# A change to a kernel

A Trainium2 kernel in raw Bass. Each change is traced through the code before it is run; then its result is given, and at the end why.

## The inputs

From the reference program:

~~~python
kernel_name = 'mk_seq_postln_d1_jaxref_r8_0a2040'
~~~

The reference program's inputs, by name, type and shape:

~~~text
L0_attn_x: float32 [8, 512, 128]
L0_attn_wq: float32 [128, 128]
L0_attn_w_down: float32 [128, 64]
L0_attn_wk_up: float32 [64, 128]
L0_attn_wv_up: float32 [64, 128]
L0_attn_wo: float32 [128, 128]
L0_ffn_norm_weight: float32 [128]
L0_ffn_router_w: float32 [8, 128]
L0_ffn_sw1: float32 [128, 512]
L0_ffn_sb1: float32 [512]
L0_ffn_sw2: float32 [512, 128]
L0_ffn_sb2: float32 [128]
L0_ffn_ew1: float32 [8, 128, 512]
L0_ffn_eb1: float32 [8, 512]
L0_ffn_ew2: float32 [8, 512, 128]
L0_ffn_eb2: float32 [8, 128]
~~~

## The kernel

This version passes the check below. Parts that the changes do not touch are left out, as marked.

~~~python
from contextlib import ExitStack
import numpy as np
import concourse.bass as bass
from concourse import mybir
F32 = mybir.dt.float32
BF16 = mybir.dt.bfloat16
F32R = mybir.dt.float32r
U32 = mybir.dt.uint32
ACT = mybir.ActivationFunctionType
ALU = mybir.AluOpType
AXIS_X = mybir.AxisListType.X
P = 128
N_HEAD = 16
PAGE = 32
ROPE_THETA = 10000.0
TOPK = 2
LN_EPS = 1e-5
RMS_EPS = 1e-8
TOPK_EPS = 1e-6
HALF = 64
PARTS = 3
TERMS = [(0, 1), (1, 0), (0, 0), (2, 0), (0, 2), (1, 1)]
COPIES = [[slice(0, 5, 2), slice(1, 6, 4), slice(3, 4)], [slice(1, 4), slice(0, 6, 5), slice(4, 5)]]
MASK_BIG = -1.0e38
class Engine:
    def __init__(self, engine):
        self.engine, self.past = engine, {}
    def wait_ge(self, sem, value):
        if value > self.past.get(sem.name, 0):
            self.past[sem.name] = value
            self.engine.wait_ge(sem, value)
def due(starts, step, offset=0):
    of = lambda b: offset if isinstance(offset, int) else offset[max(0, b + 3 - len(starts))]
    return [b for b, first in starts.items() if first + of(b) == step]
def build(nc, x, xT_in, wq2, w_downT, wkv_up, wo, norm_weight, router_wT, sw1, sw2, sb2, b1T_in,
          ew1, ew2, eb2, rope_cos, rope_sin, stack_rows, identb_in, ident_in,
          before_in, prior_in, region_in, thresholds_in, upto_in, tile_index_in, token_in, out):
    B, T, E = x.shape
    L = w_downT.shape[0]
    D = E // N_HEAD
    NE, _, H = ew1.shape
    assert E == P and D == 8 and T == 512
    QT = T // P
    NT = B * QT
    HT = H // P
    NP = N_HEAD // 2
    GH = 4
    NG = N_HEAD // GH
    PPB = P // PAGE
    N_MASK = QT * (PPB - 1)
    ROWS_CONST = PARTS + N_MASK
    ROW_TERM = PARTS
    ROW_MASK = ROW_TERM + D * len(TERMS)
    DEPTH = ROW_MASK + N_MASK
    assert DEPTH <= HALF
    SCALE = 1.0 / float(np.sqrt(D))
    VW = 32
    PAIR = 2 * D
    SLOTS = 10
    LAG = 34
    NSTACK = 3
    FT = 2 * P
    ROWS = NT * P + FT
    N_TILES = NT * P * TOPK // FT + NE - 1
    MAX_E_TILES = NT * P // FT
    NPROB = 12
    N_SHARED = NT // 2
    FINAL = [(b, b + 2) for b in range(0, B - 2, 2)] + [(B - 2, B - 1), (B - 1, B)]
    ROW_W = E + 4
    GROUPS = B * NG
    PER_B = NG * SLOTS
    PER_H = PER_B // 2
    STEPS = GROUPS * SLOTS + LAG + 10
    PROJECT = [{b: PER_B * b - (63 if b else 51) for b in range(B)}, {b: PER_B * b - (63 if b else 90) for b in range(B)}]
    FOLD = PROJECT[1][0] + 6
    FIRST = FOLD
    LOADS = [{b: PER_B * b - (23 if b else 32) for b in range(B)}, {b: PER_B * b - (23 if b else 51) for b in range(B)}]
    TOKENS = {b: PER_B * b + 64 for b in range(B)}
    WEIGHTS = {f: PER_B * 7 + (4 if f < 3 else 24 if f in (3, NE) else 44) for f in range(NE + 1)}
    MAXIMA = {(b, half): PER_B * b + PER_H * (half + 1) for b in range(B) for half in range(2)}
    VALUES = {b: PER_B * b + 12 for b in range(B)}
    FINISH = {b: PER_B * (b + 2) for b in range(B)}
    SPLIT = {f: STEPS + 7 * f + (2 if f else -6) for f in range(NE + 1)}
    SHARED = {m: STEPS + 7 * m for m in range(N_SHARED)}
    PLAIN, COS, SWAPPED, SIN = (0, 12), (2, 14), (2, 15), (4, 17)
    ROPE, HIGH, REST1, MID, LOW, STORE = (5, 19), (8, 23), (10, 25), (11, 26), (12, 27), (18, 38)
    HEADS, SHARES_OF = ((4, 4, 0), (6, 6, 1)), (8, 8, 2)
    ATTN_T, ATTN_T_OUT, WO, ADD = (14, 14, 5), (16, 16, 6), (24, 24, 12), (26, 26, 13)
    STATS, AGGR, NORM, XN = ((27, 27, 14), (28, 28, 14)), (30, 30, 15), (46, 46, 16), (55, 55, 17)
    XN_T, XN_T_OUT, XN_LO = (66, 60, 40), (68, 61, 41), (84, 66, 43)
    ROUTER, GATE, TOKEN = (76, 66, 47), (77, 67, 48), (73, 62, 45)
    SIGMOID, ABOVE, EQUAL = ((83, 68, 49), (84, 68, 49)), (85, 69, 50), (86, 69, 50)
    TIES, SUM, ORDER, CHOOSE = (87, 70, 51), (89, 70, 51), (90, 71, 52), (91, 71, 52)
    PICK, SHARES, RANK = ((92, 72, 53), (93, 72, 53)), ((94, 73, 54), (95, 73, 54)), (96, 74, 55)
    AHEAD, ROWS_OF, ROW, META = (98, 75, 56), ((102, 76, 57), (103, 76, 57)), (104, 77, 58), (105, 77, 58)
    SCATTER = [(106 + 2 * n, 80 + 4 * n, 59 + 2 * n) for n in range(TOPK * QT)]
    PLAN = FINISH[B - 1] + META[2] + 1
    LAST = SHARED[N_SHARED - 1] + 10
# ... lines 99 to 139 left out
    with ctx:
        def sb(name, shape, dt=F32, side="left"):
            return ctx.enter_context(nc.sbuf_tensor(name, shape, dt, side=side))
        def sem(name):
            return ctx.enter_context(nc.semaphore(name))
        psum = ctx.enter_context(nc.psum_tensor("psum", [P, 8, 512], F32))
        EXP_BANKS, MAX_BANKS, PV_BANK, MISC_BANKS = (0, 1, 2), (3, 4), 5, (6, 7)
        x_tok = sb("x_tok", [P, NT, E])
        ident = sb("ident", [P, P])
        ident_bf = sb("ident_bf", [P, P], BF16)
        wq_sb = sb("wq_sb", [P, 2, E])
        wkv_sb = sb("wkv_sb", [P, 3, E])
        wo_sb = sb("wo_sb", [P, E])
        nw_col = sb("nw_col", [P, 1])
        rwT_raw, rwT = sb("rwT_raw", [P, NE]), sb("rwT", [P, NE])
        b1T = sb("b1T", [P, (NE + 1) * HT])
        b2_rows = sb("b2_rows", [P, NE + 1, E])
        token = sb("token", [P, NT])
        pad = sb("pad", [P, FT // P, ROW_W])
        spill = sb("spill", [P, 3, FT // P])
        prior, ones = sb("prior", [P, P], BF16), sb("ones", [P, P], BF16)
        region = sb("region", [P, NE])
        filled = sb("filled", [P, NE])
        thresholds = sb("thresholds", [P, NE, MAX_E_TILES])
# ... lines 164 to 166 left out
        minus_half = sb("minus_half", [P, 2 * QT])
        before = sb("before", [P, NE, NE], BF16)
        W = H + HT * E
        Q_WORDS = K_WORDS = NP * T // 2
        S_WORDS = Q_WORDS + K_WORDS
        recycled = sb("recycled", [P, max(2 * S_WORDS, (NE + 1) * W)])
        w_sb = recycled[:, 0:(NE + 1) * W].rearrange("p (f w) -> p f w", w=W)
        FIRST_FFNS = S_WORDS // W
# ... lines 175 to 184 left out
        xn = [sb(f"xn{i}", [P, QT, ROW_W]) for i in range(3)]
# ... lines 186 to 197 left out
        def asb(name, shape, dt=F32):
            return att.enter_context(nc.sbuf_tensor(name, shape, dt))
# ... lines 200 to 206 left out
        V_BLOCK = GH * VW + PAIR
# ... lines 208 to 242 left out
        f_stats = sb("f_stats", [P, 2, QT, 6])
        f_moments = sb("f_moments", [P, NT, 2])
        f_rstd = sb("f_rstd", [P, NT])
        f_shift = sb("f_shift", [P, NT])
        y_pair = recycled[:, 0:B * TOPK * QT * E].rearrange("p (b k q e) -> p b k q e", b=B, k=TOPK, q=QT)
        scr_qk = nc.dram_tensor("scr_qk", [B, 2, 2, len(TERMS), HALF, T], BF16, kind="Internal").ap()
        xs_dram = nc.dram_tensor("xs_dram", [NE * ROWS + FT, ROW_W], F32, kind="Internal").ap()
        ys_dram = nc.dram_tensor("ys_dram", [TOPK * NT * P + 3 * FT, E], F32, kind="Internal").ap()
        scr_m = nc.dram_tensor("scr_m", [B, 2, PARTS * N_HEAD // 2, T], BF16, kind="Internal").ap()
# ... lines 252 to 274 left out
        s_regend, s_pad, s_padtile, s_token = sem("region_end"), sem("pad"), sem("pad_tile"), sem("token")
        s_spill = sem("spill")
        s_xs = [sem(f"xs_in{i}") for i in range(3)]
        s_ys = [sem(f"ys_out{i}") for i in range(3)]
        s_turn, s_xhi, s_xlo, s_w1, s_w2 = (sem(n) for n in ("x_turned", "x_hi", "x_lo", "w1", "w2"))
        s_hid, s_g, s_o, s_y = sem("hid"), sem("g"), sem("o"), sem("y")
        s_meta, s_ready = sem("y_meta"), sem("y_ready")
        s_bias, s_ysum, s_comb = sem("bias"), sem("y_sum"), sem("combined")
        s_yin = [sem(f"y_in{b}") for b in range(B)]
        s_fvar, s_frstd, s_final, s_out = sem("f_var"), sem("f_rstd"), sem("final"), sem("out")
        pe, act, dve, pool, sp = (Engine(e) for e in (nc.tensor, nc.scalar, nc.vector, nc.gpsimd, nc.sync))
        N_LATE = 16 * 14
        N_ROWS = 16 * 6
        N_STORE = 16 * 2 * PARTS
        def pool_did(*key):
            return s_pool, pooled[key] + 1
        def first_did(job, s):
            return s_first, 4 * (1 - s) + ("rope", "rest1", "mid", "low").index(job) + 1
        def spare_bank(key):
            return psum[:, MISC_BANKS[spare[key] % 2], :]
        def full(key):
            return s_full[spare[key] % 2], spare[key] // 2 + 1
        def freed(key):
            return s_free[spare[key] % 2], spare[key] // 2 + 1
        def bank_before(key):
            return s_free[spare[key] % 2], spare[key] // 2
        def load_of(b, half):
            return 16 * (6, 4)[half] * (b // NSTACK + 1)
        def maxima_of(b, half):
            return 32 * (2 * (b // NSTACK) + half + 1)
        def probs_at(G, s):
            return (G * SLOTS + s) % NPROB
        PV_PIECES = [(0, 0, 2 * P), (0, 2 * P, T), (1, P, 5 * P // 2), (1, 5 * P // 2, T), (3, 3 * P, T), (2, 2 * P, T)]
        def pv_of_slot(G, s):
            return 6 * G + (2 if s < GH else 5 if s < 2 * GH else 6)
        def exp_plan(g, s):
            if s < GH:
                return [(g * GH + (s ^ 1), 0, 0)]
            if s < 2 * GH:
                return [(g * GH + (s - GH ^ 1), 1, 0), (g * GH + (s - GH ^ 1), 3, 3 * P)]
            return [(g * GH + (2 * GH + 1 - s) + 2 * i, 2, 2 * P * i) for i in range(2)]
        def max_plan(g, s):
            if s < GH:
                return [(g * GH + s, 3, 0)]
            if s < 2 * GH:
                return [(g * GH + s - GH, 2, 0), (g * GH + s - GH, 0, 3 * P)]
            return [(g * GH + (s - 2 * GH) + 2 * i, 1, 2 * P * i) for i in range(2)]
        def scores_at(step):
            return (*divmod(step - LAG, SLOTS), *divmod(step, SLOTS))
        pair_of = lambda m: slice(2 * m, 2 * m + 2)
        rows_of = lambda dram, first: dram[bass.ds(first, FT), :].rearrange("(j p) e -> p j e", p=P)
        def after_attention(engine):
            engine.wait_ge(*full(("rank", B - 1)))
            engine.wait_ge(*freed(("router", B - 1)))
            engine.wait_ge(s_rows, B)
            engine.wait_ge(*pool_did("xn_lo", B - 1))
            engine.wait_ge(s_outT, GROUPS // 2)
        def sync_program():
            dma = nc.sync.dma_start
            def load_xT(b):
                dma(xT[b % NSTACK][:, :], xT_in[b]).then_inc(s_xT[b % NSTACK], 16)
            def place_rows(i):
                bf = lambda s, first, n: (stack_rows[s, first:first + n, :].bitcast(BF16).unsqueeze(1)
                                          .broadcast_to([n, NP, T]))
                for hp in range(2):
                    r = HALF * hp
                    dma(k_stack[i][r:r + PARTS, :, :], bf(1, 0, PARTS)).then_inc(s_rows_in[i], 16)
                    dma(k_stack[i][r + ROW_MASK:r + DEPTH, :, :], bf(1, PARTS, N_MASK)).then_inc(s_rows_in[i], 16)
                    dma(q_stack[i][r + ROW_MASK:r + DEPTH, :, :], bf(0, PARTS, N_MASK)).then_inc(s_rows_in[i], 16)
            def load_first_rows(b):
                i = b % NSTACK
                if b >= NSTACK:
                    sp.wait_ge(s_exp_full, PER_B * (b - NSTACK + 1))
                for hp in range(2):
                    dma(q_stack[i][HALF * hp:HALF * hp + PARTS, :, :],
                        stack_rows[0, 0:PARTS, :].bitcast(BF16).unsqueeze(1).broadcast_to([PARTS, NP, T])
                        ).then_inc(s_stack[0][i], 16)
            def load_stack(b, s, half):
                i = b % NSTACK
                heads = slice(half * NP // 2, (half + 1) * NP // 2)
                sp.wait_ge(s_store[s], N_STORE * (b + 1))
                for hp in range(2):
                    r = HALF * hp + ROW_TERM
                    dma((q_stack, k_stack)[s][i][r:r + D * len(TERMS), heads, :],
                        scr_qk[b, s, hp].rearrange("n (d j) t -> (n d) j t", d=D)[:, heads, :]
                        ).then_inc(s_stack[half][i], 16)
            def load_weights(f):
                w1, w2 = (sw1, sw2) if f == 0 else (ew1[f - 1], ew2[f - 1])
                dma(w_sb[:, f, 0:H], w1).then_inc(s_weights, 16)
                dma(w_sb[:, f, H:W].rearrange("p (t o) -> p t o", o=E),
                    w2.rearrange("(t p) o -> p t o", p=P)).then_inc(s_weights, 16)
# ... lines 366 to 374 left out
            for step in range(FIRST, LAST):
                for b, half in due(MAXIMA, step, 3):
                    sp.wait_ge(*freed(("maxima", b, half)))
                    dma(scr_m[b, half], mT[half][:, :]).then_inc(s_mst[half], 16)
                    sp.wait_ge(s_mst[half], 16 * (b + 1))
                    sp.wait_ge(s_max, PER_B * b + PER_H * (half + 1))
                    for hp in range(2):
                        dma(q_stack[b % NSTACK][HALF * hp:HALF * hp + PARTS, 4 * half:4 * half + 4, :],
                            scr_m[b, half].rearrange("(c j h) t -> h c j t", c=PARTS, h=2)[hp]
                            ).then_inc(s_mld[b % NSTACK], 16)
                for s in range(2):
                    for b in due(PROJECT[s], step, STORE[s]):
                        for c, job in enumerate(("high", "mid", "low")):
                            if c == 0:
                                sp.wait_ge(s_high[s], b + 1)
                            else:
                                sp.wait_ge(*pool_did(job, b, s) if b else first_did(job, s))
                            for hp in range(2):
                                rows = slice(HALF * hp, HALF * (hp + 1))
# ... lines 394 to 403 left out
                for b in due(VALUES, step, 2):
                    if b + NSTACK < B:
                        sp.wait_ge(*full(("values", b)))
                        load_xT(b + NSTACK)
                if step == LOADS[0][0] + 1:
                    place_rows(1)
                    load_xT(2)
                if step == PER_H + 5:
                    dma(ident[:, :], ident_in).then_inc(s_late, 16)
                    for dst, src in ((wo_sb[:, :], wo), (nw_col[:, :], norm_weight.rearrange("(p a) -> p a", a=1)),
                                     (rwT_raw[:, :], router_wT), (b1T[:, :], b1T_in),
                                     (b2_rows[:, 0, :],
                                      sb2.rearrange("(a n) -> a n", a=1).broadcast_to([P, E])),
                                     (b2_rows[:, 1:, :], eb2.unsqueeze(0).broadcast_to([P, NE, E])),
                                     (token[:, :], token_in), (before[:, :, :], before_in.bitcast(BF16)),
                                     (prior[:, :], prior_in.bitcast(BF16)), (region[:, :], region_in),
                                     (thresholds[:, :, :], thresholds_in), (upto[:, :, :], upto_in),
                                     (tile_index[:, :, :], tile_index_in)):
                        dma(dst, src).then_inc(s_late, 16)
                if step == PER_B + 5:
                    place_rows(2)
# ... lines 425 to 427 left out
                for f, first in WEIGHTS.items():
                    if step == first:
                        sp.wait_ge(s_exp_full, PER_B * (B - 1 if FIRST_FFNS <= f < 2 * FIRST_FFNS else B - 2))
                        load_weights(f)
            sp.wait_ge(s_padtile, 1)
            dma(rows_of(xs_dram, NE * ROWS), pad[:, :, :]).then_inc(s_pad, 16)
            sp.wait_ge(s_regend, 1)
            for e_ in range(NE):
                first = nc.sync.value_load(region_end[0:1, e_:e_ + 1], min_val=0, max_val=NE * ROWS - FT)
                dma(rows_of(xs_dram, first), pad[:, :, :]).then_inc(s_pad, 16)
            after_attention(sp)
            for u in range(N_TILES):
                sp.wait_ge(s_table, 1)
                row = nc.sync.value_load(table[0:1, 1, u:u + 1], min_val=0, max_val=NE * ROWS)
                sp.wait_ge(s_pad, 16 * (NE + 1))
                for i in range(3):
                    sp.wait_ge(s_scatter[i], 16 * TOPK * QT * len(range(i, B, 3)))
                sp.wait_ge(s_turn, u - 2)
                sp.wait_ge(s_meta, 5 * (u - 2))
                dma(x_in[u % 3][:, :, :], rows_of(xs_dram, row)).then_inc(s_xs[u % 3], 16)
            for r in range(3):
                sp.wait_ge(s_ys[r], 16 * 2 * len(range(r, N_TILES, 3)))
            sp.wait_ge(s_o, N_SHARED + N_TILES)
            sp.wait_ge(s_w2, N_TILES)
            sp.wait_ge(s_wlo, NE + 1)
            for b in range(B):
                for k in range(TOPK):
                    first = k * NT * P + b * T
                    dma(y_pair[:, b, k, :, :],
                        ys_dram[first:first + T, :].rearrange("(q p) e -> p q e", p=P)).then_inc(s_yin[b], 16)
            out_v = out.rearrange("b (q p) e -> b p q e", p=P)
            for b in range(B):
                sp.wait_ge(s_final, QT * (b + 1))
                dma(out_v[b], x_tok[:, b * QT:(b + 1) * QT, :]).then_inc(s_out, 16)
            sp.wait_ge(s_out, 16 * B)
        def tensor_program():
            mm, turn = nc.tensor.matmul, nc.tensor.transpose
            def exp_scores(G, s, i):
                b, g = divmod(G, NG)
# ... lines 467 to 514 left out
            def hidden(n, w, xh, xl):
                for i in range(2):
                    bank = psum[:, (2 * n + i) % 4, :]
                    pe.wait_ge(s_g, 2 * (n - 2) + i + 1)
                    for c in range(2):
                        at = slice((2 * i + c) * P, (2 * i + c + 1) * P)
                        dst = bank[:, c * FT:(c + 1) * FT]
                        mm(dst, w[:, 0, at], xh, start=True, stop=False)
                        mm(dst, w[:, 0, at], xl, start=False, stop=False)
                        ins = mm(dst, w[:, 1, at], xh, start=False, stop=True)
                    ins.then_inc(s_hid, 1)
            def project_out(n, w2):
                bank = psum[:, 4 + n % 2, :]
                pe.wait_ge(s_g, 2 * n + 2)
                pe.wait_ge(s_y, n - 1)
                for j in range(2):
                    for t4 in range(HT):
                        ins = mm(bank[:, j * P:(j + 1) * P], g_f[n % 2][:, t4, j * P:(j + 1) * P], w2[:, t4, :],
                                 start=(t4 == 0), stop=(t4 == HT - 1))
                ins.then_inc(s_o, 1)
# ... lines 535 to 646 left out
            for i in range(-1, N_TILES + 1):
                if i + 1 < N_TILES:
                    u = i + 1
                    bank = psum[:, 6 + u % 2, :]
                    pe.wait_ge(s_xs[u % 3], 16 * (u // 3 + 1))
                    pe.wait_ge(s_xlo, u - 1)
                    turn(bank[:, 0:P], x_in[u % 3][:, 0, 0:E], ident[:, :])
                    turn(bank[:, P:2 * P], x_in[u % 3][:, 1, 0:E], ident[:, :]).then_inc(s_turn, 1)
                if 0 <= i < N_TILES:
                    pe.wait_ge(s_xlo, i + 1)
                    pe.wait_ge(s_w1, i + 1)
                    hidden(N_SHARED + i, w1_cur[i % 2], x_hi[i % 2][:, :], x_lo[i % 2][:, :])
                if 0 <= i - 1:
                    pe.wait_ge(s_w2, i)
                    project_out(N_SHARED + i - 1, w2_cur[(i - 1) % 2])
        def scalar_program():
            activate = nc.scalar.activation
            def relu(n, bias):
                for t4 in range(HT):
                    k, c = divmod(t4, 2)
                    act.wait_ge(s_hid, 2 * n + k + 1)
                    act.wait_ge(s_o, n - 1)
                    ins = activate(g_f[n % 2][:, t4, :], psum[:, (2 * n + k) % 4, c * FT:(c + 1) * FT],
                                   ACT.Relu, bias=bias(t4))
                    if c == 1:
                        ins.then_inc(s_g, 1)
            for step in range(FIRST, LAST):
                X, sx, M, s = scores_at(step)
# ... lines 675 to 681 left out
                if sx == 4 and 1 <= X <= GROUPS and X % 2 == 0:
                    b, a = divmod(X // 2 - 1, 2)
                    act.wait_ge(s_pv, 6 * X)
                    if b >= 1:
                        act.wait_ge(*full(("heads", b - 1, 1)))
                    activate(outT[:, a, :], psum[:, PV_BANK, :], ACT.Copy).then_inc(s_outT, 1)
                for b, half in due(MAXIMA, step, 3):
                    act.wait_ge(*full(("maxima", b, half)))
# ... lines 690 to 693 left out
                for b in due(VALUES, step, 2):
# ... lines 695 to 697 left out
                    activate(v_of[b % 2][:, :, :, :, 0:D],
                             spare_bank(("values", b)).rearrange("p (q b i d) -> p q b i d", q=2 * QT, b=2, d=D),
                             ACT.Copy).then_inc(freed(("values", b))[0], 1)
                if step == FOLD + 1:
                    act.wait_ge(*full(("fold", 0)))
                    activate(wkv_sb[:, :, :].rearrange("p k e -> p (k e)"), spare_bank(("fold", 0))[:, 0:3 * E], ACT.Copy
                             ).then_inc(freed(("fold", 0))[0], 1)
                for s_ in range(2):
                    for b in due(PROJECT[s_], step, SIN[s_]):
                        if b == 0:
                            continue
                        act.wait_ge(*full(("swapped", b, s_)))
                        act.wait_ge(*pool_did("rest1", b - 1, s_) if b != 1 else first_did("rest1", s_))
                        activate(turned[s_][:, :], spare_bank(("swapped", b, s_)), ACT.Copy
                                 ).then_inc(freed(("swapped", b, s_))[0], 1)
                    for b in due(PROJECT[s_], step, HIGH[s_]):
                        act.wait_ge(*pool_did("rope", b, s_) if b else first_did("rope", s_))
                        act.wait_ge(s_store[s_], N_STORE * b)
                        activate(parts[s_][:, 0, :], turned[s_][:, :], ACT.Copy).then_inc(s_high[s_], 1)
                for b in due(FINISH, step, ATTN_T_OUT):
                    act.wait_ge(*full(("attnT", b)))
                    if b >= 1:
                        act.wait_ge(*full(("wo", b - 1)))
                    activate(attnT[:, :], spare_bank(("attnT", b)), ACT.Copy).then_inc(freed(("attnT", b))[0], 1)
                for b in due(FINISH, step, XN_T_OUT):
                    act.wait_ge(*full(("xnT", b)))
                    if b >= 1:
                        act.wait_ge(*pool_did("xn_lo", b - 1))
                    activate(xnT[:, :], spare_bank(("xnT", b)), ACT.Copy)
                    activate(xnT_hi[:, b * QT:(b + 1) * QT, :].rearrange("p q t -> p (q t)"),
                             spare_bank(("xnT", b)), ACT.Copy).then_inc(freed(("xnT", b))[0], 1)
                for b in due(FINISH, step, TOKEN):
                    act.wait_ge(s_late, N_LATE)
                    act.wait_ge(s_scatter[b % 3], 16 * TOPK * QT * (b // 3))
                    activate(xn[b % 3][:, :, E + 1], token[:, b * QT:(b + 1) * QT], ACT.Copy).then_inc(s_token, 1)
                for b in due(FINISH, step, GATE):
                    act.wait_ge(*full(("router", b)))
                    if b:
                        act.wait_ge(s_route, 19 * (b - 1) + 10)
                    activate(gate[:, :, :].rearrange("p q n -> p (q n)"),
                             spare_bank(("router", b))[:, 0:QT * NE], ACT.Exp, scale=-1.0
                             ).then_inc(freed(("router", b))[0], 1)
                for f in due(SPLIT, step):
# ... lines 741 to 745 left out
                    for s_ in range(2):
                        act.wait_ge(s_store[s_], N_STORE * B)
                    activate(w1_split[:, f, 0, :], w_sb[:, f, 0:H], ACT.Copy, scale=nw_col[:, 0:1]).then_inc(s_whi, 1)
                for m in due(SHARED, step, 1):
                    relu(m, lambda t4: b1T[:, t4:t4 + 1])
            after_attention(act)
            act.wait_ge(s_table, 1)
            for i in range(-1, N_TILES):
                if i + 1 < N_TILES:
                    u = i + 1
                    act.wait_ge(s_turn, u + 1)
                    act.wait_ge(s_hid, 2 * (N_SHARED + u - 1))
                    activate(x_hi[u % 2][:, :], psum[:, 6 + u % 2, 0:FT], ACT.Copy).then_inc(s_xhi, 1)
                if 0 <= i:
                    expert = nc.scalar.value_load(table[0:1, 0, i:i + 1], min_val=0, max_val=NE - 1)
                    relu(N_SHARED + i, lambda t4: b1T[:, bass.ds((expert + 1) * HT + t4, 1)])
            for b in range(B):
                act.wait_ge(s_frstd, 2 * [first <= b < last for first, last in FINAL].index(True) + 2)
                for t in range(b * QT, (b + 1) * QT):
                    activate(x_tok[:, t, :], x_tok[:, t, :], ACT.Identity, bias=f_shift[:, t:t + 1],
                             scale=f_rstd[:, t:t + 1]).then_inc(s_final, 1)
        def vector_program():
            v = nc.vector
            def plan_tiles():
                dve.wait_ge(*pool_did("xn_lo", B - 1))
                dve.wait_ge(s_outT, GROUPS // 2)
                dve.wait_ge(*freed(("rank", B - 1)))
                v.tensor_copy(region_end[:, :], filled[:, :]).then_inc(s_regend, 1)
                v.tensor_tensor(cum[:, :], filled[:, :], region[:, :], ALU.subtract).then_inc(s_plan, 1)
                dve.wait_ge(s_plan, 1)
                v.tensor_tensor(over[:, :, :], cum[:, :].unsqueeze(2).broadcast_to([P, NE, MAX_E_TILES]),
                                thresholds[:, :, :], ALU.is_gt).then_inc(s_plan, 1)
                dve.wait_ge(s_plan, 2)
                v.tensor_reduce(n_tiles[:, :], over[:, :, :], AXIS_X, ALU.add).then_inc(s_plan, 1)
                dve.wait_ge(s_plan, 3)
                v.tensor_tensor(cum_all[:, :, :], n_tiles[:, :].unsqueeze(1).broadcast_to([P, NE, NE]),
                                upto[:, :, :], ALU.mult).then_inc(s_plan, 1)
                dve.wait_ge(s_plan, 4)
                v.tensor_reduce(cum[:, :], cum_all[:, :, :], AXIS_X, ALU.add).then_inc(s_plan, 1)
                per_tile = lambda a: a[:, :].unsqueeze(1).broadcast_to([P, N_TILES, NE])
                dve.wait_ge(s_plan, 5)
                v.tensor_tensor(passed[:, :, :], tile_index[:, :, :], per_tile(cum), ALU.is_ge).then_inc(s_plan, 1)
                dve.wait_ge(s_plan, 6)
                v.tensor_tensor(passed_n[:, :, :], passed[:, :, :], per_tile(n_tiles), ALU.mult).then_inc(s_plan, 1)
                dve.wait_ge(s_plan, 7)
                v.tensor_reduce(t_before[:, :], passed_n[:, :, :], AXIS_X, ALU.add).then_inc(s_plan, 1)
                v.tensor_reduce(t_expert[:, :], passed[:, :, :], AXIS_X, ALU.add).then_inc(s_plan, 1)
                dve.wait_ge(s_plan, 9)
                v.tensor_tensor(t_before[:, :], tile_index[:, :, 0], t_before[:, :], ALU.subtract).then_inc(s_plan, 1)
                v.tensor_scalar(t_row[:, :], t_expert[:, :], float(ROWS), None, ALU.mult).then_inc(s_plan, 1)
                dve.wait_ge(s_plan, 11)
                v.scalar_tensor_tensor(out=t_row[:, :], in0=t_before[:, :], scalar=float(FT), in1=t_row[:, :],
                                       op0=ALU.mult, op1=ALU.add).then_inc(s_plan, 1)
                v.tensor_scalar(table[:, 0, :], t_expert[:, :], float(NE - 1), None, ALU.min).then_inc(s_plan, 1)
                dve.wait_ge(s_plan, 12)
                v.tensor_scalar(table[:, 1, :], t_row[:, :], float(NE * ROWS), None, ALU.min).then_inc(s_table, 1)
            for step in range(FIRST, LAST):
                if step == FINISH[0] - 4:
# ... lines 804 to 1003 left out
            for i in range(-1, N_TILES + 2):
# ... lines 1005 to 1018 left out
                if i + 1 < N_TILES:
                    u = i + 1
                    dve.wait_ge(s_xhi, u + 1)
                    dve.wait_ge(s_hid, 2 * (N_SHARED + u - 1))
                    v.tensor_tensor(x_lo[u % 2][:, :], psum[:, 6 + u % 2, 0:FT], x_hi[u % 2][:, :].bitcast(F32),
                                    ALU.subtract).then_inc(s_xlo, 1)
                if 0 <= i - 2:
                    u, n = i - 2, N_SHARED + i - 2
                    dve.wait_ge(s_y, n + 1)
                    v.tensor_tensor(y_out[u % 3][:, :, :], y_out[u % 3][:, :, :],
                                    y_share[u % 3][:, :].unsqueeze(2).broadcast_to([P, 2, E]), ALU.mult
                                    ).then_inc(s_ready, 1)
                if 0 <= i < N_TILES:
                    u = i
                    dve.wait_ge(s_o, N_SHARED + u - 1)
                    v.tensor_copy(w2_cur[u % 2][:, :, :],
                                  w_sb[:, bass.ds(expert[u] + 1, 1), H:W].squeeze(1)
# ... lines 1036 to 1045 left out
                    v.scalar_tensor_tensor(out=y_row_f[:, :], in0=second[:, :], scalar=float(NT * P),
                                           in1=x_meta(1), op0=ALU.mult, op1=ALU.add).then_inc(s_meta, 1)
                    v.tensor_tensor(y_share[u % 3][:, :], second[:, :], x_meta(3), ALU.mult).then_inc(s_meta, 1)
                    dve.wait_ge(s_meta, 5 * u + 2)
                    dve.wait_ge(s_spill, 1)
                    v.tensor_tensor(y_row[u % 3][:, :], y_row_f[:, :], spill[:, u % 3, :], ALU.min
                                    ).then_inc(s_meta, 1)
                    dve.wait_ge(s_meta, 5 * u + 3)
                    v.tensor_tensor(y_share[u % 3][:, :], y_share[u % 3][:, :], x_meta(2), ALU.add
                                    ).then_inc(s_meta, 1)
            tiles_of = lambda b: slice(b * QT, (b + 1) * QT)
            for i in range(B + 1):
                if i < B:
                    dve.wait_ge(s_bias, i + 1)
                    dve.wait_ge(s_ysum, i + 1)
                    v.tensor_tensor(x_tok[:, tiles_of(i), :], x_tok[:, tiles_of(i), :], y_pair[:, i, 0, :, :],
                                    ALU.add).then_inc(s_comb, 1)
                if 0 <= i - 1:
                    b = i - 1
                    dve.wait_ge(s_comb, 9 * b + 1)
                    for j in range(QT):
                        v.bn_stats(f_stats[:, b % 2, j, :], x_tok[:, b * QT + j, :]).then_inc(s_comb, 1)
                    dve.wait_ge(s_comb, 9 * b + 5 + (i < B))
                    for j in range(QT):
                        v.bn_aggr(f_moments[:, b * QT + j, :], f_stats[:, b % 2, j, :]).then_inc(s_comb, 1)
                    dve.wait_ge(s_comb, 9 * b + 9 + (i < B))
                    v.tensor_scalar(f_rstd[:, tiles_of(b)], f_moments[:, tiles_of(b), 1], LN_EPS, None, ALU.add)
                    v.tensor_scalar(f_shift[:, tiles_of(b)], f_moments[:, tiles_of(b), 0], -1.0, None, ALU.mult
                                    ).then_inc(s_fvar, 1)
        def gpsimd_program():
            g = nc.gpsimd
            for i in range(2):
                pool.wait_ge(s_pool, 2 * i)
                g.memset(v_aug[i][:, :, :], 0.0).then_inc(s_pool, 1)
                pool.wait_ge(s_pool, 2 * i + 1)
                g.memset(v_of[i][:, :, :, :, D:D + 1], 1.0).then_inc(s_pool, 1)
            pool.wait_ge(s_pool, 4)
            g.memset(minus_half[:, :], -0.5).then_inc(s_pool, 1)
            for step in range(FIRST, LAST):
                for s_ in range(2):
                    for b in due(PROJECT[s_], step, ROPE[s_]):
# ... lines 1087 to 1090 left out
                        pool.wait_ge(s_rope_in, 32)
                        g.tensor_tensor(turned[s_][:, :], turned[s_][:, :], sin_sb[:, :], ALU.mult).then_inc(s_pool, 1)
                    for b in due(PROJECT[s_], step, ROPE[s_]):
                        if b == 0:
                            continue
                        pool.wait_ge(s_pool, pooled["rope", b, s_])
                        pool.wait_ge(*freed(("plain", b, s_)))
                        g.tensor_tensor(turned[s_][:, :], turned[s_][:, :], raw[s_][:, :], ALU.add).then_inc(s_pool, 1)
                    for b in due(PROJECT[s_], step, REST1[s_]):
                        if b == 0:
# ... lines 1101 to 1116 left out
                for b in due(FINISH, step, NORM):
# ... lines 1118 to 1135 left out
                    pool.wait_ge(s_pool, pooled["norm", b, 5 + QT])
                    g.tensor_tensor(rms[:, :], rms[:, :], minus_half[:, 0:QT], ALU.pow).then_inc(s_pool, 1)
                for b in due(FINISH, step, XN):
                    pool.wait_ge(s_pool, pooled["xn", b])
                    pool.wait_ge(s_scatter[b % 3], 16 * TOPK * QT * (b // 3))
                    g.tensor_tensor(xn[b % 3][:, :, 0:E], x_tok[:, b * QT:(b + 1) * QT, :],
                                    rms[:, :].unsqueeze(2).broadcast_to([P, QT, E]), ALU.mult).then_inc(s_pool, 1)
                for b in due(FINISH, step, XN_LO):
                    flat = lambda a: a[:, b * QT:(b + 1) * QT, :].rearrange("p q t -> p (q t)")
# ... lines 1145 to 1148 left out
                for n in range(TOPK * QT):
                    for b in due(FINISH, step, SCATTER[n]):
                        j, k = divmod(n, TOPK)
                        pool.wait_ge(s_rows, b + 1)
                        pool.wait_ge(s_token, b + 1)
                        if B - 3 <= b < B - 1:
                            ended = sum(1 for first in SHARED.values() if first + 9 < step)
                            if ended:
                                pool.wait_ge(s_y, ended)
                        g.indirect_dma_start(
                            xs_dram, bass.IndirectOffsetOnAxis(row_of[:, k, b * QT + j:b * QT + j + 1], 0),
                            xn[b % 3][:, j, :], None).then_inc(s_scatter[b % 3], 16)
            for u in range(N_TILES):
                pool.wait_ge(s_ready, u + 1)
                pool.wait_ge(s_meta, 5 * u + 5)
                for j in range(2):
                    g.indirect_dma_start(ys_dram, bass.IndirectOffsetOnAxis(y_row[u % 3][:, j:j + 1], 0),
                                         y_out[u % 3][:, j, :], None).then_inc(s_ys[u % 3], 16)
                if u < B:
                    pool.wait_ge(s_pool, len(pooled))
                    pool.wait_ge(s_bias, u)
                    pool.wait_ge(s_y, N_SHARED)
                    g.tensor_tensor(x_tok[:, u * QT:(u + 1) * QT, :], x_tok[:, u * QT:(u + 1) * QT, :],
                                    b2_rows[:, 0:1, :].broadcast_to([P, QT, E]), ALU.add).then_inc(s_bias, 1)
            def sum_rows(b):
                pool.wait_ge(s_yin[b], 16 * TOPK)
                g.tensor_tensor(y_pair[:, b, 0, :, :], y_pair[:, b, 0, :, :], y_pair[:, b, 1, :, :], ALU.add
                                ).then_inc(s_ysum, 1)
            summed = 0
            for n, (first, last) in enumerate(FINAL):
                for b in range(summed, min(last + 3, B)):
                    sum_rows(b)
                summed = min(last + 3, B)
                of = slice(first * QT, last * QT)
                pool.wait_ge(s_fvar, last)
                pool.wait_ge(s_frstd, 2 * n)
                g.tensor_tensor(f_rstd[:, of], f_rstd[:, of], minus_half[:, 0:(last - first) * QT], ALU.pow
                                ).then_inc(s_frstd, 1)
                pool.wait_ge(s_frstd, 2 * n + 1)
                g.tensor_tensor(f_shift[:, of], f_shift[:, of], f_rstd[:, of], ALU.mult).then_inc(s_frstd, 1)
        sync_program()
        tensor_program()
        scalar_program()
        vector_program()
        gpsimd_program()
_INS = ["L0_attn_x", "L0_attn_xT", "L0_attn_wq2", "L0_attn_w_downT", "L0_attn_wkv_up", "L0_attn_wo",
        "L0_ffn_norm_weight", "L0_ffn_router_wT", "L0_ffn_sw1", "L0_ffn_sw2", "L0_ffn_sb2", "L0_ffn_b1T",
        "L0_ffn_ew1", "L0_ffn_ew2", "L0_ffn_eb2"]
def columns(E):
    pair, half, d = np.meshgrid(np.arange(N_HEAD // 2), np.arange(2), np.arange(E // N_HEAD), indexing="ij")
    return (pair * 2 * (E // N_HEAD) + half * (E // N_HEAD) + d).transpose(1, 2, 0).ravel()
def laid_out(inputs):
    x, wq, wk, wo = (inputs[f"L0_attn_{n}"] for n in ("x", "wq", "wk_up", "wo"))
    E = x.shape[2]
    cols = columns(E)
    rows = wo.reshape(2, 2, 4, E // N_HEAD, E).transpose(0, 2, 1, 3, 4).reshape(E, E)
# ... lines 1205 to 1214 left out
def shape_constants(T, E, n_expert, n_token):
    D = E // N_HEAD
# ... lines 1217 to 1229 left out
            start = tile * P
            mask_q.append(np.where((t >= start) & (t < start + page * PAGE), MASK_BIG, 0.0))
            mask_k.append(((t >= start + page * PAGE) & (t < start + (page + 1) * PAGE)) * 1.0)
    stack_rows = bf16(np.stack([np.concatenate([np.zeros((PARTS, T)), mask_q]),
                                np.concatenate([-np.ones((PARTS, T)), mask_k])]))
    e = np.arange(n_expert)
    n_rows = n_token + 2 * P
    wide = lambda a: np.ascontiguousarray(np.broadcast_to(a.astype(np.float32), (P,) + a.shape))
    prior = bf16(np.triu(np.ones((P, P)), 1))
    n_tiles = n_token * TOPK // (2 * P) + n_expert - 1
    thresholds = np.broadcast_to(2 * P * np.arange(n_token // (2 * P)), (n_expert, n_token // (2 * P)))
    tile_index = np.broadcast_to(np.arange(n_tiles)[:, None], (n_tiles, n_expert))
    return [rope_cos, rope_sin, stack_rows, bf16(np.eye(P)), np.eye(P, dtype=np.float32), bf16(wide(e[None, :] < e[:, None])),
            prior, wide(e * n_rows), wide(thresholds), wide(e[None, :] <= e[:, None]), wide(tile_index),
            np.arange(n_token, dtype=np.float32).reshape(-1, P).T]
def kernel(**inputs):
    import numpy as _np
    import concourse.bacc as _bacc
    from concourse import mybir as _mybir
    from concourse.bass_utils import run_bass_kernel_spmd as _run
    nc = _bacc.Bacc("TRN2", target_bir_lowering=False, num_devices=1)
    arrays, args = {}, []
    def give(name, a):
        a = _np.ascontiguousarray(a)
        arrays[name] = a
        args.append(nc.dram_tensor(name, a.shape, _mybir.dt.from_np(a.dtype), kind="ExternalInput").ap())
    given = laid_out(inputs)
    for name in _INS:
        give(f"in_{name}", given[name])
    B, T, E = inputs["L0_attn_x"].shape
    for i, a in enumerate(shape_constants(T, E, inputs["L0_ffn_ew1"].shape[0], B * T)):
        give(f"const_{i}", a)
    args.append(nc.dram_tensor("out", (B, T, E), F32, kind="ExternalOutput").ap())
    build(nc, *args)
    r = _run(nc, [arrays], core_ids=[0])
    return r.results[0]["out"]
~~~

## The check

Each version is built for the chip and then run in the instruction-level simulator with its race detector on. The run must end, and the outputs must be finite and agree with the reference within bounds. A version can fail by a data race, a semaphore race, a deadlock, NaN or inf, wrong values, a read of memory that it has not written, or a refusal by the build. The simulator fills memory that was never written with NaN and refuses most reads of bytes that still belong to an earlier tile. The race detector takes semaphore waits and drains, with what follows from them, as order. Queue order serves between TensorE's matmuls and transposes, except in the row-tile case below; on another engine it does not order a compute instruction's write after an earlier compute instruction's read, whatever the distance. It also counts as data races, when nothing orders them, two engines on one PSUM bank and 32-partition quadrant, reads included; two matmuls from different row tiles of one tiling mode into one bank and quadrant; and two Pool instructions in which different Q7 cores both read or both write the same 16 partitions, the cores being counted from each operand's start partition. A wait on an engine's compute instruction covers its earlier compute instructions. Most reads of SBUF or PSUM bytes last written under another tensor's name are refused, padding included.

## Change 1, to the kernel above

~~~diff
--- before.py
+++ after.py
@@ -65,7 +65,6 @@
     MAX_E_TILES = NT * P // FT
     NPROB = 12
     N_SHARED = NT // 2
-    FINAL = [(b, b + 2) for b in range(0, B - 2, 2)] + [(B - 2, B - 1), (B - 1, B)]
     ROW_W = E + 4
     GROUPS = B * NG
     PER_B = NG * SLOTS
@@ -154,7 +153,7 @@
         rwT_raw, rwT = sb("rwT_raw", [P, NE]), sb("rwT", [P, NE])
         b1T = sb("b1T", [P, (NE + 1) * HT])
         b2_rows = sb("b2_rows", [P, NE + 1, E])
-        token = sb("token", [P, NT])
+        token, home = sb("token", [P, FT // P]), sb("home", [P, NT])
         pad = sb("pad", [P, FT // P, ROW_W])
         spill = sb("spill", [P, 3, FT // P])
         prior, ones = sb("prior", [P, P], BF16), sb("ones", [P, P], BF16)
@@ -280,10 +279,10 @@
         s_hid, s_g, s_o, s_y = sem("hid"), sem("g"), sem("o"), sem("y")
         s_meta, s_ready = sem("y_meta"), sem("y_ready")
         s_bias, s_ysum, s_comb = sem("bias"), sem("y_sum"), sem("combined")
-        s_yin = [sem(f"y_in{b}") for b in range(B)]
-        s_fvar, s_frstd, s_final, s_out = sem("f_var"), sem("f_rstd"), sem("final"), sem("out")
+        s_yin = [[sem(f"y_in{b}_{k}") for k in range(TOPK)] for b in range(B)]
+        s_fvar, s_frstd, s_final, s_final_v, s_out = (sem(n) for n in ("f_var", "f_rstd", "final", "final_v", "out"))
         pe, act, dve, pool, sp = (Engine(e) for e in (nc.tensor, nc.scalar, nc.vector, nc.gpsimd, nc.sync))
-        N_LATE = 16 * 14
+        N_LATE = 16 * 15
         N_ROWS = 16 * 6
         N_STORE = 16 * 2 * PARTS
         def pool_did(*key):
@@ -323,6 +322,11 @@
             return (*divmod(step - LAG, SLOTS), *divmod(step, SLOTS))
         pair_of = lambda m: slice(2 * m, 2 * m + 2)
         rows_of = lambda dram, first: dram[bass.ds(first, FT), :].rearrange("(j p) e -> p j e", p=P)
+        ACT_TILES = QT // 2
+        def ended_tiles(b):
+            return QT * (b + 1) if b < B - 1 else QT * (B - 1) + ACT_TILES
+        def final_bank(b):
+            return psum[:, (6, 7, 0, 1, 2, 3, 4, 5)[b], :]
         def after_attention(engine):
             engine.wait_ge(*full(("rank", B - 1)))
             engine.wait_ge(*freed(("router", B - 1)))
@@ -415,7 +419,7 @@
                                      (b2_rows[:, 0, :],
                                       sb2.rearrange("(a n) -> a n", a=1).broadcast_to([P, E])),
                                      (b2_rows[:, 1:, :], eb2.unsqueeze(0).broadcast_to([P, NE, E])),
-                                     (token[:, :], token_in), (before[:, :, :], before_in.bitcast(BF16)),
+                                     (token[:, :], token_in[:, 0:FT // P]), (home[:, :], token_in[:, FT // P:]), (before[:, :, :], before_in.bitcast(BF16)),
                                      (prior[:, :], prior_in.bitcast(BF16)), (region[:, :], region_in),
                                      (thresholds[:, :, :], thresholds_in), (upto[:, :, :], upto_in),
                                      (tile_index[:, :, :], tile_index_in)):
@@ -454,10 +458,12 @@
                 for k in range(TOPK):
                     first = k * NT * P + b * T
                     dma(y_pair[:, b, k, :, :],
-                        ys_dram[first:first + T, :].rearrange("(q p) e -> p q e", p=P)).then_inc(s_yin[b], 16)
+                        ys_dram[first:first + T, :].rearrange("(p q) e -> p q e", q=QT)).then_inc(s_yin[b][k], 16)
             out_v = out.rearrange("b (q p) e -> b p q e", p=P)
             for b in range(B):
-                sp.wait_ge(s_final, QT * (b + 1))
+                sp.wait_ge(s_final, ended_tiles(b))
+                if b == B - 1:
+                    sp.wait_ge(s_final_v, QT - ACT_TILES)
                 dma(out_v[b], x_tok[:, b * QT:(b + 1) * QT, :]).then_inc(s_out, 16)
             sp.wait_ge(s_out, 16 * B)
         def tensor_program():
@@ -659,6 +665,22 @@
                 if 0 <= i - 1:
                     pe.wait_ge(s_w2, i)
                     project_out(N_SHARED + i - 1, w2_cur[(i - 1) % 2])
+            flat = lambda a: a.rearrange("p q e -> p (q e)")
+            for b in range(B):
+                pe.wait_ge(s_xlo, N_TILES)
+                pe.wait_ge(s_bias, B)
+                if b >= 2:
+                    pe.wait_ge(s_g, 2 * (N_SHARED + N_TILES))
+                if b >= 6:
+                    pe.wait_ge(s_y, N_SHARED + N_TILES)
+                mm(final_bank(b), ident[:, :], flat(x_tok[:, b * QT:(b + 1) * QT, :]), start=True, stop=False,
+                   skip_group_check=True)
+            for b in range(B):
+                for k in range(TOPK):
+                    pe.wait_ge(s_yin[b][k], 16)
+                    ins = mm(final_bank(b), ident[:, :], flat(y_pair[:, b, k, :, :]), start=False,
+                             stop=(k == TOPK - 1), skip_group_check=True)
+                ins.then_inc(s_ysum, 1)
         def scalar_program():
             activate = nc.scalar.activation
             def relu(n, bias):
@@ -729,7 +751,7 @@
                 for b in due(FINISH, step, TOKEN):
                     act.wait_ge(s_late, N_LATE)
                     act.wait_ge(s_scatter[b % 3], 16 * TOPK * QT * (b // 3))
-                    activate(xn[b % 3][:, :, E + 1], token[:, b * QT:(b + 1) * QT], ACT.Copy).then_inc(s_token, 1)
+                    activate(xn[b % 3][:, :, E + 1], home[:, b * QT:(b + 1) * QT], ACT.Copy).then_inc(s_token, 1)
                 for b in due(FINISH, step, GATE):
                     act.wait_ge(*full(("router", b)))
                     if b:
@@ -760,10 +782,11 @@
                     expert = nc.scalar.value_load(table[0:1, 0, i:i + 1], min_val=0, max_val=NE - 1)
                     relu(N_SHARED + i, lambda t4: b1T[:, bass.ds((expert + 1) * HT + t4, 1)])
             for b in range(B):
-                act.wait_ge(s_frstd, 2 * [first <= b < last for first, last in FINAL].index(True) + 2)
-                for t in range(b * QT, (b + 1) * QT):
-                    activate(x_tok[:, t, :], x_tok[:, t, :], ACT.Identity, bias=f_shift[:, t:t + 1],
-                             scale=f_rstd[:, t:t + 1]).then_inc(s_final, 1)
+                act.wait_ge(s_frstd, 2 * b + 2)
+                for j in range(QT if b < B - 1 else ACT_TILES):
+                    t = b * QT + j
+                    activate(x_tok[:, t, :], final_bank(b)[:, j * E:(j + 1) * E], ACT.Identity,
+                             bias=f_shift[:, t:t + 1], scale=f_rstd[:, t:t + 1]).then_inc(s_final, 1)
         def vector_program():
             v = nc.vector
             def plan_tiles():
@@ -1054,24 +1077,24 @@
                     v.tensor_tensor(y_share[u % 3][:, :], y_share[u % 3][:, :], x_meta(2), ALU.add
                                     ).then_inc(s_meta, 1)
             tiles_of = lambda b: slice(b * QT, (b + 1) * QT)
-            for i in range(B + 1):
-                if i < B:
-                    dve.wait_ge(s_bias, i + 1)
-                    dve.wait_ge(s_ysum, i + 1)
-                    v.tensor_tensor(x_tok[:, tiles_of(i), :], x_tok[:, tiles_of(i), :], y_pair[:, i, 0, :, :],
-                                    ALU.add).then_inc(s_comb, 1)
-                if 0 <= i - 1:
-                    b = i - 1
-                    dve.wait_ge(s_comb, 9 * b + 1)
-                    for j in range(QT):
-                        v.bn_stats(f_stats[:, b % 2, j, :], x_tok[:, b * QT + j, :]).then_inc(s_comb, 1)
-                    dve.wait_ge(s_comb, 9 * b + 5 + (i < B))
-                    for j in range(QT):
-                        v.bn_aggr(f_moments[:, b * QT + j, :], f_stats[:, b % 2, j, :]).then_inc(s_comb, 1)
-                    dve.wait_ge(s_comb, 9 * b + 9 + (i < B))
-                    v.tensor_scalar(f_rstd[:, tiles_of(b)], f_moments[:, tiles_of(b), 1], LN_EPS, None, ALU.add)
-                    v.tensor_scalar(f_shift[:, tiles_of(b)], f_moments[:, tiles_of(b), 0], -1.0, None, ALU.mult
-                                    ).then_inc(s_fvar, 1)
+            for b in range(B):
+                dve.wait_ge(s_ysum, b + 1)
+                if b >= 2:
+                    dve.wait_ge(s_comb, 8 * (b - 1))
+                for j in range(QT):
+                    v.bn_stats(f_stats[:, b % 2, j, :], final_bank(b)[:, j * E:(j + 1) * E]).then_inc(s_comb, 1)
+                dve.wait_ge(s_comb, 8 * b + 4)
+                for j in range(QT):
+                    v.bn_aggr(f_moments[:, b * QT + j, :], f_stats[:, b % 2, j, :]).then_inc(s_comb, 1)
+                dve.wait_ge(s_comb, 8 * b + 8)
+                v.tensor_scalar(f_rstd[:, tiles_of(b)], f_moments[:, tiles_of(b), 1], LN_EPS, None, ALU.add)
+                v.tensor_scalar(f_shift[:, tiles_of(b)], f_moments[:, tiles_of(b), 0], -1.0, None, ALU.mult
+                                ).then_inc(s_fvar, 1)
+            for j in range(ACT_TILES, QT):
+                t = (B - 1) * QT + j
+                dve.wait_ge(s_frstd, 2 * B - 1)
+                v.tensor_scalar(x_tok[:, t, :], final_bank(B - 1)[:, j * E:(j + 1) * E], f_moments[:, t, 0:1],
+                                f_rstd[:, t:t + 1], ALU.subtract, ALU.mult).then_inc(s_final_v, 1)
         def gpsimd_program():
             g = nc.gpsimd
             for i in range(2):
@@ -1170,21 +1193,11 @@
                     pool.wait_ge(s_y, N_SHARED)
                     g.tensor_tensor(x_tok[:, u * QT:(u + 1) * QT, :], x_tok[:, u * QT:(u + 1) * QT, :],
                                     b2_rows[:, 0:1, :].broadcast_to([P, QT, E]), ALU.add).then_inc(s_bias, 1)
-            def sum_rows(b):
-                pool.wait_ge(s_yin[b], 16 * TOPK)
-                g.tensor_tensor(y_pair[:, b, 0, :, :], y_pair[:, b, 0, :, :], y_pair[:, b, 1, :, :], ALU.add
-                                ).then_inc(s_ysum, 1)
-            summed = 0
-            for n, (first, last) in enumerate(FINAL):
-                for b in range(summed, min(last + 3, B)):
-                    sum_rows(b)
-                summed = min(last + 3, B)
-                of = slice(first * QT, last * QT)
-                pool.wait_ge(s_fvar, last)
-                pool.wait_ge(s_frstd, 2 * n)
-                g.tensor_tensor(f_rstd[:, of], f_rstd[:, of], minus_half[:, 0:(last - first) * QT], ALU.pow
-                                ).then_inc(s_frstd, 1)
-                pool.wait_ge(s_frstd, 2 * n + 1)
+            for b in range(B):
+                of = slice(b * QT, (b + 1) * QT)
+                pool.wait_ge(s_fvar, b + 1)
+                g.tensor_tensor(f_rstd[:, of], f_rstd[:, of], minus_half[:, 0:QT], ALU.pow).then_inc(s_frstd, 1)
+                pool.wait_ge(s_frstd, 2 * b + 1)
                 g.tensor_tensor(f_shift[:, of], f_shift[:, of], f_rstd[:, of], ALU.mult).then_inc(s_frstd, 1)
         sync_program()
         tensor_program()
@@ -1233,6 +1246,8 @@
     stack_rows = bf16(np.stack([np.concatenate([np.zeros((PARTS, T)), mask_q]),
                                 np.concatenate([-np.ones((PARTS, T)), mask_k])]))
     e = np.arange(n_expert)
+    n = np.arange(n_token)
+    rows = np.arange(2 * P).reshape(2, P)
     n_rows = n_token + 2 * P
     wide = lambda a: np.ascontiguousarray(np.broadcast_to(a.astype(np.float32), (P,) + a.shape))
     prior = bf16(np.triu(np.ones((P, P)), 1))
@@ -1241,7 +1256,7 @@
     tile_index = np.broadcast_to(np.arange(n_tiles)[:, None], (n_tiles, n_expert))
     return [rope_cos, rope_sin, stack_rows, bf16(np.eye(P)), np.eye(P, dtype=np.float32), bf16(wide(e[None, :] < e[:, None])),
             prior, wide(e * n_rows), wide(thresholds), wide(e[None, :] <= e[:, None]), wide(tile_index),
-            np.arange(n_token, dtype=np.float32).reshape(-1, P).T]
+            np.concatenate([rows.T, (n // T * T + n % P * (T // P) + n % T // P).reshape(-1, P).T], 1).astype(np.float32)]
 def kernel(**inputs):
     import numpy as _np
     import concourse.bacc as _bacc
~~~

### Trace

1. Hunks in order.
- `FINAL` removed.
- `token` shrinks to [P, 2]; new `home` [P, NT].
- `s_yin` becomes one semaphore per (b, k); new `s_final_v`; `N_LATE` 16*14 to 16*15.
- New `ACT_TILES` = 2, `ended_tiles`, `final_bank(b)` = banks 6, 7, 0, 1, 2, 3, 4, 5.
- The late load splits into `token` and `home`.
- `y_pair` loads use "(p q)"; the store waits on `ended_tiles(b)` and, for the last b, `s_final_v`.
- TensorE: identity matmuls add `x_tok` and both `y_pair` halves into `final_bank(b)`, incrementing `s_ysum`.
- ScalarE copies `home` into `xn[..., E+1]`.
- ScalarE final activations read `final_bank(b)`; two tiles only for the last b.
- VectorE statistics read `final_bank(b)`; two new `tensor_scalar` finish tiles j = 2, 3 of the last b.
- GpSimd: `sum_rows` removed, rstd and shift per b.
- The host builds the wider `token_in`.

2. Counts. The bank tuple has 8 entries and `WEIGHTS` uses `PER_B * 7`, so B = 8, QT = 4, NT = 32. The late block had `ident` plus 13 pairs = 14 DMAs; it now has 1 + 14 = 15, matching `N_LATE`. New semaphores: 8 more `s_yin` and one `s_final_v`. `token_in` has 2 + 32 columns, and the slices `0:2` and `2:` fit `token` and `home`. `home` is written by its DMA and read after `act.wait_ge(s_late, N_LATE)`.

3. Row layout. Token n = b*512 + q*128 + p gets home b*512 + p*4 + q. For n = 129: home 1*4 + 1 = 5. The load "(p q) e -> p q e" with q = 4 places row 5 at p = 1, q = 1, which is where `x_tok[1, b*4+1]` holds token 129. `token[p, j]` = j*128 + p equals the first two columns of the old array. The lines that build `spill` from `token` are left out.

4. Seed matmuls: are banks free? Each output is [128, 512] fp32, one bank, with `start=True`.
- Banks 6, 7 (b = 0, 1): last read by the `x_hi` copy and then `x_lo`, which waits `s_xhi`. `pe.wait_ge(s_xlo, N_TILES)` covers both.
- Banks 0 to 3 (b = 2..5): read by `relu`, two `s_g` increments per n; the wait for 2*(N_SHARED + N_TILES) covers them.
- Banks 4, 5 (b = 6, 7): the evacuation that increments `s_y` is left out; the wait is for N_SHARED + N_TILES, the same counting as `pe.wait_ge(s_y, n - 1)` in `project_out`.
- `x_tok` is read after `s_bias` reaches 8, the last GpSimd write to it.
Each bank holds one group, so no later `start=True` clears another group's bits. The Trainium skill, PSUM — Partial Sum Buffer, states that the clear covers only the bank of the output. `skip_group_check` is a keyword whose handling the Trainium skill does not say.

5. Accumulating matmuls. Each waits on its own `s_yin[b][k]` at 16, a full count from one DMA. `s_ysum` rises by one on the k = 1 matmul, reaching b + 1. The `y_pair` DMAs wait on `s_ys`, `s_o`, `s_w2`, `s_wlo`, none of which depends on the seed matmuls, so no cycle forms. During the writes into bank(b+1), VectorE reads bank(b), a different bank.

6. VectorE statistics, b = 0, 1, 2, 7. `s_comb` gains 8 per b. b = 0: stats bring it to 4, wait 4, aggregates to 8, wait 8. b = 1: waits 12 and 16. b = 2 rewrites `f_stats[:, 0]` after waiting 8, the end of the b = 0 aggregates. b = 7: waits 48, 60, 64. All reachable. `bn_stats` takes one PSUM input, a read VectorE may make. `s_fvar` fires on the second `tensor_scalar`, which covers the first.

7. GpSimd chain. For b: wait `s_fvar` b + 1, pow raises `s_frstd` to 2b + 1, wait 2b + 1, multiply raises it to 2b + 2. The dropped wait `s_frstd >= 2n` ordered consecutive groups; slices `of` are disjoint and all operands start at partition 0, so each core keeps its own partitions. One engine increments `s_frstd`, in order.

8. ScalarE for b = 0..6. `act.wait_ge(s_frstd, 2b + 2)` follows `s_fvar` b + 1, which follows `s_comb` 8b + 8, so VectorE's `bn_stats` reads of bank(b) have ended. It also follows `s_ysum` b + 1, which covers the seed matmul's read of `x_tok` before ScalarE overwrites it. VectorE is by then on other banks. These seven trips close on that wait.

9. The last trip, b = 7, bank 5. ScalarE waits `s_frstd >= 16` and then runs, for j = 0, 1, `activate(x_tok[:, t, :], final_bank(b)[:, j * E:(j + 1) * E], ...)`: columns 0:128 and 128:256 of bank 5, all 128 partitions. VectorE waits `s_frstd >= 2 * B - 1` = 15 and then runs, for j = 2, 3, `v.tensor_scalar(x_tok[:, t, :], final_bank(B - 1)[:, j * E:(j + 1) * E], ...)`: columns 256:384 and 384:512 of bank 5, all 128 partitions. Does anything order one pair after the other?
- VectorE's waits in that loop are only on `s_frstd`; it never waits on `s_final`.
- ScalarE's wait of 16 comes from GpSimd's multiply, which follows `s_fvar` = 8 and `s_frstd` = 15. `s_fvar` = 8 is raised by a VectorE instruction issued before the two new ones, so it does not cover them.
- `s_final_v` is waited on only by the sync engine.
Two engines therefore read one bank in all four quadrants with no order. The check counts this as a data race, reads included. The Trainium skill, PSUM — Partial Sum Buffer, reports the collision for a ScalarE read against a VectorE read even on disjoint columns.

10. Remaining places. The VectorE formula (x − mean)*rstd matches ScalarE's x*rstd + shift with shift = −mean*rstd; both pointer scalars are fp32. `f_rstd` is read after 15, its pow. The store waits: b = 0 for 4, b = 6 for 28, b = 7 for 28 + 2 = 30, which is ScalarE's total, plus `s_final_v` = 2. Written tiles 28, 29 and 30, 31 are disjoint.

11. Weighing. Counts, layout and waits close without deadlock or wrong values in the printed lines. The one fault found is the unordered pair of ScalarE and VectorE reads of bank 5 in step 9, which is missing an order on every schedule. A refusal over `skip_group_check` would come earlier but no printed line supports it. The forecast is a data race on PSUM bank 5 at the end of the run.

Verdict before the run: it fails with a data race (chance of passing: 6 in 100).

### Result

The version failed with a data race.

~~~text
PsumBankConflict: PSUM bank conflict (core 0): Activation READ(psum) and the earlier DVE READ(psum) both use PSUM bank 5, partitions 0-31, and nothing orders them: the earlier instruction is DVE instruction #1237 and engine Activation is only synchronized with DVE instructions through #1235.
Prior Instruction I-12105 : DVE TensorScalarPtr out=[dt.float32@x_tok_set+3968:[[4096, 128], [1, 128]]] in=[dt.float32@psum_set+2944:[[4096, 128], [1, 128]], dt.float32@f_moments_set+62:[[64, 128], [1, 1]], dt.float32@f_rstd_set+31:[[32, 128], [1, 1]]] op0=AluOpType.subtract reverse0=False op1=AluOpType.mult reverse1=False apply_transpose=False is_tensor_scalar_addr=False is_scalar_tensor_tensor=False is_tensor_tensor_scan=False negate_second_output=False  update:S[final_v]++1
Current Instruction I-8603 : ACT Activation wait:S[f_rstd]>=16 out=[dt.float32@x_tok_set+3584:[[4096, 128], [1, 128]]] in=[dt.float32@psum_set+2560:[[4096, 128], [1, 128]], dt.float32@f_shift_set+28:[[32, 128], [1, 1]], dt.float32@f_rstd_set+28:[[32, 128], [1, 1]], 0] func=ActivationFunctionType.Identity  update:S[final]++1
~~~

## Trying a fix

Step 9 found this fault: DVE #1237 reads psum offset 2944 (bank 5, j = 3) and Activation reads 2560 (j = 0), while its wait on f_rstd covers DVE only through #1235. ScalarE must wait for `s_final_v`; VectorE's pair becomes ready first, at 15.

~~~diff
--- before.py
+++ after.py
@@ -784,4 +784,6 @@
             for b in range(B):
                 act.wait_ge(s_frstd, 2 * b + 2)
+                if b == B - 1:
+                    act.wait_ge(s_final_v, QT - ACT_TILES)
                 for j in range(QT if b < B - 1 else ACT_TILES):
                     t = b * QT + j
~~~

At b = 7 ScalarE now waits for `s_final_v` to reach 2, so both VectorE reads of bank 5 end before its two reads. VectorE's pair needs only `s_frstd` 15, never ScalarE, so no cycle forms. Both increments are counted and the sync engine's wait still holds. Banks of earlier b differ. The remaining risk is a second fault that stood behind this one, such as wrong values from the left-out lines around `token` and `home`. Chance of passing: 88 in 100.

The patched version passed the check.

The run confirms that the wait on `s_final_v` orders the reads and that nothing else failed; the patched version was not run on a chip. The fault is cured; the overlap of the last four tiles between the engines is given up. "must wait" is too strong: VectorE could wait on `s_final` ≥ 30 instead. "never ScalarE" is false: `s_ysum` follows `s_g`, raised by ScalarE's `relu`; only its final activations are not needed.

## Why change 1 failed

The check counts two engines on one PSUM bank and quadrant as a race when nothing orders them, reads included. Before the change the final activations read and wrote `x_tok` in SBUF, all on ScalarE, so no two engines met in a bank there. A chip would be harmed whenever the two engines' reads overlap in time (not run): by the page that step 9 names, such a collision ends with status 1004, and colliding readers mostly get wrong data.

The trace in hindsight. The forecast of a data race on this bank was right, and step 9 decided it. Step 3 rested on left-out lines for `spill`, and step 4 on the left-out evacuation behind `s_y` for banks 4 and 5. The doubt of steps 4 and 11 about `skip_group_check` is settled, since the kernel built and ran. The patched version keeps the waits on `s_g` and `s_y`, and the check raised nothing there.

To carry over. When the evacuation of one PSUM result is split between ScalarE and VectorE, compute the bank and quadrant of each engine's read; reads of disjoint columns in one bank and quadrant still need an order between the two engines, by a semaphore wait directly or through another engine. Separate banks or separate quadrants need none for this rule.
